# A change to a kernel

A Trainium2 kernel in raw Bass. Each change is traced through the code before it is run; then its result is given, and at the end why.

## The inputs

The reference program's inputs, by name, type and shape:

~~~text
x: float32 [8, 128, 128]
cond_1024: float32 [8, 128]
fside_Bx1x1024x16_0: float32 [8, 1, 128, 16]
L0_cond_router_W: float32 [256, 8]
L0_cond_router_bias: float32 [8]
L0_cond_w1: float32 [128, 256]
L0_cond_w3: float32 [128, 256]
L0_cond_w2: float32 [256, 128]
L0_cond_W1e: float32 [8, 128, 128]
L0_cond_W2e: float32 [8, 128, 128]
L0_ffn_router_w: float32 [8, 128]
L0_ffn_w1: float32 [128, 1536]
L0_ffn_w2: float32 [1536, 128]
L1_cond_W_z: float32 [128, 128]
L1_cond_U_z: float32 [128, 128]
L1_cond_C_z: float32 [128, 128]
L1_cond_b_z: float32 [128]
L1_cond_W_r: float32 [128, 128]
L1_cond_U_r: float32 [128, 128]
L1_cond_C_r: float32 [128, 128]
L1_cond_b_r: float32 [128]
L1_cond_W: float32 [128, 128]
L1_cond_U: float32 [128, 128]
L1_cond_C: float32 [128, 128]
L1_cond_b: float32 [128]
L1_ffn_W1: float32 [8, 128, 512]
L1_ffn_b1: float32 [8, 512]
L1_ffn_W2: float32 [8, 512, 128]
L1_ffn_b2: float32 [8, 128]
L1_ffn_gate_w: float32 [128, 8]
L1_ffn_gate_b: float32 [8]
L1_ffn_temperature: float32 []
L2_cond_W: float32 [128, 128]
L2_cond_fc_bias: float32 [128]
L2_ffn_gate_w: float32 [128, 8]
L2_ffn_gate_b: float32 [8]
L2_ffn_w1: float32 [8, 128, 512]
L2_ffn_b1: float32 [8, 512]
L2_ffn_w2: float32 [8, 512, 128]
L2_ffn_b2: float32 [8, 128]
L3_cond_Wx: float32 [128, 128]
L3_cond_Wh: float32 [128, 128]
L3_cond_b: float32 [128]
L3_ffn_P_w: float32 [64, 128]
L3_ffn_U1: float32 [12, 64]
L3_ffn_U2: float32 [12, 64]
L3_ffn_U3: float32 [12, 64]
L3_ffn_W1: float32 [12, 512, 128]
L3_ffn_W2: float32 [12, 128, 512]
L3_ffn_b2: float32 [12, 128]
~~~

## The kernel

This version passes the check below. Parts that the changes do not touch are left out, as marked.

~~~python
from contextlib import ExitStack
import concourse.bass as bass
from concourse import mybir
F32 = mybir.dt.float32
F32R = mybir.dt.float32r
ALU = mybir.AluOpType
ACT = mybir.ActivationFunctionType
AX = mybir.AxisListType
P = 128
B, T, D = 8, 128, 128
CT = 32
CHUNKS = T // CT
N = CT * B
TILES = N // P
E = 8
E3 = 12
NR3 = 3
F = 512
Q = F // P
# ... lines 20 to 36 left out
def layer_units(stream, k, first=0, last=LU):
# ... lines 38 to 47 left out
SIG_SLOT = [AT["C", 5, k] + 5 for k in range(CHUNKS)]
SIG_SLOT[2] = AT["C", 5, CHUNKS - 1] + 1
SIG_LATE = SIG_SLOT[1]
GELU_AGAIN = AT["F", 5, 1]
W1_SLOTS = [AT[stream, i, k] for k in (1, 2) for stream, i in zip("AAABBB", (7, 10, 13, 6, 7, 10))]
# ... lines 53 to 59 stand in the diff
    return u[0] in "CF" and u[:2] != ("C", 0) or u[0] in "AB" and u[1] in SET_ENDS
DOWNS = [n for n, u in enumerate(UNITS) if fills_y(u)]
# ... lines 62 to 73 left out
    return [2 * (n - C3), 2 * (n - C3) + 1] if C3 <= n < C3 + CT else []
L3_SCORE, L3_DW = [C3 + CT // 2 + i for i in (0, 8)]
# ... lines 76 to 82 stand in the diff
    stream, i, k = unit(n)
# ... lines 84 to 91 stand in the diff
    names += [("zp", unit(n - 3)[2])] if unit(n - 3)[:2] == ("A", LU - 1) else []
    names += [("mid", 3)] if n == MID_SLOT + 4 else []
# ... lines 94 to 106 left out
def m_of(*name):
    return M_PRO + X.index(name)
# ... lines 109 to 111 left out
def routed(l, k):
    return 2 * k + l + 1 + ((l, k) == (1, CHUNKS - 1))
def at(start, n):
    return slice(start, start + n)
def made_by_act(n):
    return sum(stream in "FAB" or stream == "C" and i > 1 for stream, i, c in UNITS[:n + 1])
class OwnOrder:
    def __init__(self, engine, sem):
        self.engine, self.sem, self.n = engine, sem, 0
# ... lines 121 to 124 left out
def adaln_ffn_program(nc, a, out):
    with ExitStack() as ctx:
        def sb(name, shape, dtype=F32, scope=ctx):
            return scope.enter_context(nc.sbuf_tensor(name, shape, dtype))
        def parts(name, shape):
            return sb(name + "_hi", shape, F32R), sb(name + "_lo", shape, F32R)
        def psum(name):
            return ctx.enter_context(nc.psum_tensor(name, [P, 512], F32))
        def sem(name):
            return ctx.enter_context(nc.semaphore(name))
        ident = sb("ident", [P, P])
        sel_pair = sb("sel_pair", [P, N], F32R)
        rank_mask = sb("rank_mask", [P, B])
        earlier = sb("earlier", [P, E3, E3])
# ... lines 139 to 145 stand in the diff
        l3_b2 = sb("l3_b2", [P, D])
        condT = sb("condT", [D, B])
        bc = sb("bc", [P, 3 * E + 1])
        inv_temp = sb("inv_temp", [P, 1])
        b1T = sb("b1T", [P, 2 * E * Q])
# ... lines 151 to 161 left out
        product = sb("product", [P, 2 * N])
# ... lines 163 to 166 left out
        x1 = sb("x1", [P, T * B])
# ... lines 168 to 186 left out
        with ExitStack() as raw:
            stage = sb("stage", [P, E3 * F], scope=raw)
            l3_up_turned = sb("l3_up_turned", [P, E3, F], scope=raw)
# ... lines 190 to 208 left out
        with ExitStack() as early:
            l0_up = sb("l0_up", [P, E, P], scope=early)
            l0_dn = sb("l0_dn", [P, E, D], scope=early)
            l0_w13 = sb("l0_w13", [P, 2, 2 * P], scope=early)
            l0_w2 = sb("l0_w2", [P, 2, D], scope=early)
# ... lines 214 to 220 stand in the diff
            gru_w = sb("gru_w", [P, 3, D], scope=early)
            gru_u = sb("gru_u", [P, 3, D], scope=early)
            pair_bias = sb("pair_bias", [40, 4 * D], scope=early)
            gru_c = sb("gru_c", [P, 3 * D], scope=early)
            l0f_rw_in = sb("l0f_rw_in", [E, D], scope=early)
# ... lines 226 to 246 left out
        gap = sb("gap", [P, NG])
        table = sb("table", [P, 1])
# ... lines 249 to 255 stand in the diff
        mix2 = sb("mix2", [P, TILES, E3])
        top = sb("top", [P, E])
# ... lines 258 to 266 stand in the diff
            return t[:, :, :].rearrange("p e n -> p (e n)")
        def mix_places(l, c):
# ... lines 269 to 277 left out
        def mix_of(l, c, e, experts):
            for place, n in mix_places(l, c):
                if e < n:
                    return place.rearrange("p (i e t) -> p e i t", i=TILES, e=n)[:, at(e, experts), :, :]
                e -= n
# ... lines 283 to 288 left out
        Y = [psum("Y0"), psum("Y1")]
# ... lines 290 to 297 left out
        ld_bias, third_ready = sem("ld_bias"), sem("third_ready")
# ... lines 299 to 302 left out
        y_full, y_free = sem("y_full"), sem("y_free")
        m_full, m_free = sem("m_full"), sem("m_free")
        e_full, ga_full, gd_full = sem("e_full"), sem("ga_full"), sem("gd_full")
        l3_hid = sem("l3_hid")
        set_up = sem("set_up")
        l0_sig, silu_done = sem("l0_sig"), sem("silu_done")
# ... lines 309 to 315 stand in the diff
        mix_loaded = [sem(f"mix_loaded_{group}") for group in range(3)]
        summed = (sem("l1_summed"), sem("l2_summed"))
# ... lines 318 to 324 stand in the diff
        relu_done = sem("relu_done")
        rnn_pre, rnn_h = sem("rnn_pre"), sem("rnn_h")
# ... lines 327 to 339 left out
        small_loads = [
# ... lines 341 to 344 left out
            (cond_pair[32:40, :], a["cond_1024"]),
            (pair_bias[:, 0:D], a["L1_cond_b_z"].unsqueeze(0).to_broadcast([40, D])),
            (pair_bias[:, D:2 * D], a["L1_cond_b_r"].unsqueeze(0).to_broadcast([40, D])),
            (pair_bias[:, 2 * D:3 * D], a["L1_cond_b"].unsqueeze(0).to_broadcast([40, D])),
            (pair_bias[:, 3 * D:], a["L2_cond_fc_bias"].unsqueeze(0).to_broadcast([40, D])),
# ... lines 350 to 356 stand in the diff
            (l3_u_in[0:E3, :], a["L3_ffn_U1"]),
            (l3_u_in[E3:2 * E3, :], a["L3_ffn_U2"]),
            (l3_u_in[2 * E3:, :], a["L3_ffn_U3"]),
        ]
        late_loads = [(gru_w[:, g, :], a["L1_cond_W" + suffix]) for g, suffix in enumerate(("_z", "_r", ""))]
        late_loads += [(gru_u[:, g, :], a["L1_cond_U" + suffix]) for g, suffix in enumerate(("_z", "_r", ""))]
        late_loads += [
            (gate_w[:, 0, :], a["L1_ffn_gate_w"]),
            (gate_w[:, 1, :], a["L2_ffn_gate_w"]),
            (rnn_b[:, :], a["L3_cond_b"].unsqueeze(1)),
# ... lines 367 to 377 stand in the diff
        def bank_of(*name):
            return M[m_of(*name) % 2]
        block = ctx.enter_context(nc.Block())
        @block.sync
        def _(sp):
            x_by_step = a["x"].rearrange("b t d -> t b d")
            sp.dma_start(x_in[0:CT, :, :], x_by_step[0:CT, :, :]).then_inc(ld_x[0], 16)
            sp.dma_start(x_in[CT:T, :, :], x_by_step[CT:T, :, :]).then_inc(ld_x[1], 16)
            for dst, src in first_loads:
                sp.dma_start(dst, src).then_inc(ld_first, 16)
            sp.dma_start(l0_up[:, :, :], a["L0_cond_W1e"].rearrange("e c h -> c e h")).then_inc(ld_l0, 16)
            sp.dma_start(l0_w2[:, :, :], a["L0_cond_w2"].rearrange("(q p) d -> p q d", p=P)).then_inc(ld_l0, 16)
            sp.dma_start(l0_dn[:, :, :], a["L0_cond_W2e"].rearrange("e h c -> h e c")).then_inc(ld_l0, 16)
            sp.dma_start(l0f_up[:, :], a["L0_ffn_w1"]).then_inc(ld_l0f, 16)
# ... lines 392 to 398 stand in the diff
                sp.dma_start(dst, src).then_inc(ld_bias, 16)
            def load_pair(slot, to, source, pair, signal):
                sp.wait_ge(u_full, slot)
                sp.dma_start(to, source[:, at(2 * pair, 2)]).then_inc(signal, 16)
# ... lines 403 to 413 left out
            for b in range(W1_LOADS):
                sp.wait_ge(u_full, PACE[4] + 3 * b)
                sp.dma_start(stage[at(b * 32, 32), :].rearrange("p (j d) -> p j d", d=32),
                             a["L3_ffn_W1"].rearrange("e (j p) d -> p (e j) d", p=32)[:, :, at(b * 32, 32)]).then_inc(ld_w1, 16)
            def store_mix(l, c):
                done = MIXES.index((l, c)) + 1
                sp.wait_ge(mix_ready, done)
# ... lines 421 to 423 left out
            def load_mix(l, c, pieces=range(E)):
                done = MIXES.index((l, c)) + 1
                sp.wait_ge(mix_stored, 16 * (P // 32) * done)
                e = 0
                for piece, (place, experts) in enumerate(mix_places(l, c)):
                    if piece in pieces:
                        sp.dma_start(place.rearrange("p (i n) -> p i n", i=TILES),
                                     dmix[done - 1, :, at(e, experts), :].rearrange("i e n -> i (e n)").unsqueeze(0)
                                     .to_broadcast([P, TILES, experts * P])).then_inc(mix_loaded[min(piece, 2)], 16)
                    e += experts
            def load_w2(third, first):
                for b in range(W2_LOADS):
                    sp.wait_ge(u_full, first + b)
# ... lines 437 to 445 left out
            def store_spread(c):
                sp.wait_ge(comb_ready, 2 * CHUNKS + c + (c > 0))
# ... lines 448 to 450 left out
            def load_spread(c):
                sp.wait_ge(dw_stored, 16 * (P // 32) * (c + 1))
                if c:
                    sp.wait_ge(weighted_full, c * (E3 // 2))
                else:
                    sp.wait_ge(summed[0], CHUNKS)
                    sp.wait_ge(summed[1], CHUNKS - 1)
                sp.dma_start(l3_bc[:, :, :].rearrange("p e n -> p (e n)"),
                             dw1[c, :, :, :].rearrange("i e n -> (i e n)").unsqueeze(0).to_broadcast([P, N * E3])).then_inc(dw_loaded, 16)
# ... lines 460 to 464 left out
            for c in range(CHUNKS):
# ... lines 466 to 468 left out
                for i in range(TILES):
                    last = (c, i) == (CHUNKS - 1, TILES - 1)
                    sp.wait_ge(y_free, Y0_L3 + c * Y_L3 + (i + 1) * E3 // 4 + last)
# ... lines 472 to 474 left out
            sp.wait_ge(out_done, (CHUNKS * B - P // CT // 2) * 16)
            sp.wait_ge(out_last, P // CT // 2 * 16)
        @block.gpsimd
        def _(pool):
            own = OwnOrder(pool, pool_own)
# ... lines 480 to 488 stand in the diff
            own(pool.memset(earlier[:, :, :], 1.0))
            pool.memset(ones_row[:, :], 1.0).then_inc(consts, 1)
            own(pool.memset(sel_pair[:, :].bitcast(F32), 0.0))
            pool.memset(pair_w[:, :].bitcast(F32), 0.0).then_inc(zeros, 1)
# ... lines 493 to 510 left out
            def add(out, in0, in1):
# ... lines 512 to 516 left out
            own(nc.gpsimd.tensor_tensor(out=least, in0=least, in1=earlier[:, 0:E, 0:E].unsqueeze(1).to_broadcast([P, g, E, E]),
                                        op=ALU.mult))
            own(nc.gpsimd.tensor_tensor(out=both, in0=least, in1=least.rearrange("p g a b -> p g b a"), op=ALU.subtract))
            own(add(least[:, :, :, 0:4], both[:, :, :, 0:4], both[:, :, :, 4:8]))
# ... lines 521 to 527 stand in the diff
                                    op=ALU.subtract).then_inc(pair_ready, 1)
            pool.wait_ge(pair_ready, 1)
            pool.wait_ge(ld_late, 16 * LATE)
            nc.gpsimd.tensor_scalar(gru_u[:, 2, :], gru_u[:, 2, :], 0.5, None, ALU.mult).then_inc(gru_scaled, 1)
            pool.wait_ge(gru_scaled, 1)
            def gru_keep_of(step):
                h = h_states[:, at((step - 1) % CT * B, B)]
                if step:
                    pool.wait_ge(gru_h, step)
                pool.wait_ge(gru_gates, 2 * step + 2)
# ... lines 538 to 557 stand in the diff
            def scaled_low(c, j):
                pool.wait_ge(scaled_hi, c * (E3 // 2) + j + 1)
# ... lines 560 to 562 left out
                nc.gpsimd.tensor_tensor(out=scaled[1][:, 2 * j:2 * j + 2, :].rearrange("p e n -> p (e n)"),
                                        in0=source[:, j % 2, :],
                                        in1=scaled[0][:, 2 * j:2 * j + 2, :].rearrange("p e n -> p (e n)"),
                                        op=ALU.subtract).then_inc(scaled_all, 1)
            def hidden_low(c, half):
                pool.wait_ge(l3_hid_hi, 2 * c + half + 1)
                nc.gpsimd.tensor_tensor(out=hid3[1][:, half, :], in0=gated[:, half, :], in1=hid3[0][:, half, :],
                                        op=ALU.subtract).then_inc(l3_hid_all, 1)
# ... lines 571 to 580 left out
        def _(sc):
# ... lines 582 to 588 left out
            sc.wait_ge(zeros, 1)
            load_small(small_loads[:9])
            def sigmoid_c():
                sc.wait_ge(m_free, M_PRO)
                nc.scalar.activation(sig_a[:, 0:T * B // P * E], score[:, 0:T * B // P * E], ACT.Sigmoid).then_inc(l0_sig, 1)
            def mid_copies(n):
                if n == MID_SLOT + 1:
                    m = bank_of("mid", 0)
                    sc.wait_ge(m_full, m_of("mid", 0) + 1)
                    nc.scalar.activation(l2_uT[:, :], m[:, 0:P], ACT.Copy)
                    nc.scalar.activation(l2_wT[:, :], m[:, P:2 * P], ACT.Copy).then_inc(m_free, 1)
                if n == MID_SLOT + 2:
                    m = bank_of("mid", 2)
# ... lines 602 to 607 stand in the diff
                    sc.wait_ge(m_free, m_of("mid", 3))
                    nc.scalar.activation(l3_sT[:, :], bank_of("mid", 3)[:, 0:NR3 * E3], ACT.Copy).then_inc(m_free, 1)
# ... lines 610 to 643 left out
            def sigmoid_l0(n):
                if n in SIG_SLOT:
                    sc.wait_ge(m_free, m_of("logits", SIG_SLOT.index(n)) + 1)
# ... lines 647 to 663 left out
            def scaled_first_high(j):
                sc.wait_ge(weighted_full, j + 1)
                sc.wait_ge(u_full, AT["B", 2 * j + 1, CHUNKS - 1] + 1)
                nc.scalar.activation(scaled[0][:, 2 * j:2 * j + 2, :].rearrange("p e n -> p (e n)"), l3_weighted[:, j % 2, :],
                                     ACT.Copy).then_inc(scaled_hi, 1)
# ... lines 669 to 763 left out
        def _(dve):
            own = OwnOrder(dve, dve_own)
            v = nc.vector
            def tt(out, in0, in1, op):
                return v.tensor_tensor(out=out, in0=in0, in1=in1, op=op)
# ... lines 769 to 772 left out
            def stt(out, in0, scalar, in1, op0, op1):
                return v.scalar_tensor_tensor(out=out, in0=in0, scalar=scalar, in1=in1, op0=op0, op1=op1)
            def grp(t, g, n):
                return t[:, 0:g * n].rearrange("p (g n) -> p g n", g=g)
            def over(t, g, n):
                return t[:, 0:g].unsqueeze(2).to_broadcast([P, g, n])
            def by_tile(bank):
# ... lines 780 to 838 left out
            def split_l1(step):
# ... lines 840 to 845 left out
                cols = at(half * (N // 2), N // 2)
# ... lines 847 to 875 left out
            def route_c(tiles, parts):
                g = len(tiles)
                cols, den_c, okay_c = at(tiles[0] * E, g * E), den[:, at(tiles[0], g)], okay[:, at(tiles[0], g)]
# ... lines 879 to 934 left out
            def finish(n):
                stream, i, k = unit(n)
                if (stream, i) == ("C", 0):
                    dve.wait_ge(e_full, k + 1)
                    stt(silu[:, :], act[:, :], 1.0, U[n % 2][:, :], ALU.add, ALU.mult).then_inc(silu_done, 1)
                if (stream, i) == ("C", 1):
                    dve.wait_ge(u_full, n + 1)
                    dve.wait_ge(silu_done, k + 1)
                    stt(gated[:, n % 4, :], silu[:, :], 0.5, U[n % 2][:, :], ALU.mult, ALU.mult).then_inc(gd_full, 1)
            def add_l0(n, part):
# ... lines 945 to 948 left out
                if (stream, i) == ("C", 1):
                    if part == 0:
                        dve.wait_ge(y_full, j + 1)
                        v.tensor_copy(acc_a[:, :, :], by_tile(Y[j % 2])).then_inc(y_free, 1)
                        dve.wait_ge(y_free, j + 1)
# ... lines 954 to 960 left out
            def taken(*name):
                dve.wait_ge(m_full, m_of(*name) + 1)
                return bank_of(*name)
            def later_set_up():
                m = taken("mid", 1)
                dve.wait_ge(m_free, m_of("mid", 0) + 1)
                tt(pair_bias[:, 0:3 * D], pair_bias[:, 0:3 * D], m[0:40, 0:3 * D], ALU.add).then_inc(m_free, 1)
            def take_sums(n):
# ... lines 969 to 971 left out
                if (stream, i, k) == ("C", 5, 0):
                    dve.wait_ge(m_free, m_of("mid", 2) + 1)
                if (stream, i, k) == ("C", 5, 1):
                    dve.wait_ge(m_free, m_of("mid", 3) + 1)
                if (stream, i) == ("C", 5):
                    ts(c0[k % 2][:, :], taken("c", k)[:, 0:N], 1.0 / 3.0, ALU.mult).then_inc(m_free, 1)
                if (stream, i) == ("F", 5):
                    tt(x1[:, at(k * N, N)], xT[:, at(k * N, N)], taken("f", k)[:, 0:N], ALU.add).then_inc(m_free, 1)
                stream, i, k = unit(n - 5)
                if (stream, i) == ("C", 5):
                    v.tensor_copy(score[:, 0:S], taken("logits", k)[:, 0:S]).then_inc(m_free, 1)
            def turn_w1(n):
                if n in W1_SLOTS:
# ... lines 985 to 991 stand in the diff
                    e = W1_SLOTS.index(n - 2)
                    dve.wait_ge(w1_hi, e + 1)
                    tt(l3_up[1][:, e, :], l3_up_turned[:, e, :], l3_up[0][:, e, :], ALU.subtract).then_inc(w1_split, 1)
            def w2_low(e):
                dve.wait_ge(w2_hi, e + 1)
                tt(l3_dn[1][:, e, :, :], l3_dn_turned[:, e, :, :], l3_dn[0][:, e, :, :], ALU.subtract).then_inc(w2_split, 1)
# ... lines 998 to 1006 left out
            def route_f_quarter(n, quarter):
                for k, slot in enumerate(SIG_SLOT):
                    place = 4 * (n - slot - 1) + quarter - 1
# ... lines 1010 to 1013 left out
                    if place in (3, 4):
                        rank_mask_top(TILES, E, (cmp_a, cmp_b), parts=(place - 3,))
                    if place in (5, 6, 7):
                        f_router_weights(k, (place - 5,))
            def chunk_of(t, k):
                return t[:, at(k * N, N)]
# ... lines 1020 to 1031 stand in the diff
                l, x = int(stream == "B"), chunk_of(x1, k)
                ends = i == LU - 1
                ins = tt(chunk_of(x3, k) if ends and l else x, x, product[:, at(part * N, N)], ALU.add)
# ... lines 1035 to 1042 left out
                add_weighed(n, 1)
            def add_layer(n, lags):
# ... lines 1045 to 1057 stand in the diff
            def routing_scores(l, k):
                bank = taken(f"logits{l}", k)
                tt(grp(score, TILES, E), grp(bank, TILES, E),
                   bc[:, (1 + l) * E:(2 + l) * E].unsqueeze(1).to_broadcast([P, TILES, E]), ALU.add).then_inc(m_free, 1)
                dve.wait_ge(m_free, m_of(f"logits{l}", k) + 1)
# ... lines 1063 to 1065 left out
            def layer_sums(n):
                stream, i, k = unit(n - 3)
                if (stream, i) == ("A", LU - 1):
                    tt(z1m[:, :].rearrange("p (t b) -> p t b", b=B), taken("zp", k)[:, N:].rearrange("p (t b) -> p t b", b=B),
                       rank_mask[:, 0:B].unsqueeze(1).to_broadcast([P, CT, B]), ALU.mult).then_inc(z_scaled, 1)
                stream, i, k = unit(n - 4)
# ... lines 1072 to 1085 stand in the diff
                          turned[:, :, :].unsqueeze(2).to_broadcast([P, TILES, P // 32, 32]),
                          group_mask[:, :].unsqueeze(1).unsqueeze(3).to_broadcast([P, TILES, P // 32, 32]), ALU.mult)
            def turn_mix(l, k):
                done = MIXES.index((l, k))
                dve.wait_ge(comb_ready, routed(l, k))
                if done:
                    dve.wait_ge(mix_stored, 16 * (P // 32) * done)
# ... lines 1093 to 1099 stand in the diff
                        if back == 0:
                            routing_scores(l, k)
                        slow = (l, k) == (0, 0)
                        if back == 1:
# ... lines 1104 to 1106 left out
                        if back == 2 + slow:
                            rank_mask_top(TILES, E, (cmp_a, cmp_b))
                        if back == 3:
                            softmax_terms(routed(l, k), TILES, E)
# ... lines 1111 to 1119 stand in the diff
                              h3[:, at(c * N + B, N)].rearrange("p (t b) -> p b t", b=B)).then_inc(l3_ready, 1)
            def l3_residual(c):
# ... lines 1122 to 1125 left out
            def l3_scores(idx, bank):
                dve.wait_ge(m_full, idx + 1)
                v.tensor_copy(R3[0][:, :], bank[:, 0:GR * E3]).then_inc(m_free, 1)
                dve.wait_ge(m_free, idx + 1)
# ... lines 1130 to 1134 left out
            def l3_weights(c):
                dve.wait_ge(comb_ready, 2 * CHUNKS + c + (c > 0))
                turn_weights(third[:, :, :], third_turned, dwT_third).then_inc(third_ready, 1)
# ... lines 1138 to 1146 left out
            def l3_scale_first(j):
# ... lines 1148 to 1151 left out
                tt(l3_weighted[:, j % 2, :].rearrange("p (e i t) -> p e i t", e=2, i=TILES), bc_of(j), twice(l3_in), ALU.mult).then_inc(weighted_full, 1)
            def l3_low_first(j):
                dve.wait_ge(scaled_hi, j + 1)
                dve.wait_ge(y_full, filled_by("B", 2 * j + 1, CHUNKS - 1) + 1)
                tt(scaled[1][:, 2 * j:2 * j + 2, :].rearrange("p e n -> p (e n)"), l3_weighted[:, j % 2, :],
                   scaled[0][:, 2 * j:2 * j + 2, :].rearrange("p e n -> p (e n)"), ALU.subtract).then_inc(scaled_odd, 1)
# ... lines 1158 to 1200 left out
            for n in range(A_START, SLOTS):
# ... lines 1202 to 1215 left out
                for part in range(0 if later else 2, 4):
                    add_l0(n - 3, part)
                layer_sums(n)
# ... lines 1219 to 1225 stand in the diff
            def l3_scale(c, j):
                done = c * (E3 // 2) + j
# ... lines 1228 to 1230 left out
                tt(weighted[:, j % 2, :].rearrange("p (e i t) -> p e i t", e=2, i=TILES), bc_of(j), twice(l3_in), ALU.mult).then_inc(weighted_full, 1)
# ... lines 1232 to 1234 left out
            def l3(c, route_next):
# ... lines 1236 to 1248 left out
                dve.wait_ge(m_full, sums + 1)
                if c:
                    dve.wait_ge(out_done, c * (B * 16))
                v.tensor_copy(acc_a[:, :, :], by_tile(M[0])).then_inc(m_free, 1)
                dve.wait_ge(m_free, sums + 1)
# ... lines 1254 to 1256 left out
                for j, (i, e0, count) in enumerate(down_groups(c)):
                    dve.wait_ge(y_full, y0 + j + 1)
                    for e4 in range(count):
# ... lines 1260 to 1264 left out
                        else:
                            ins.then_inc(y_free, 1)
                            dve.wait_ge(y_free, y0 + j + 1)
# ... lines 1268 to 1275 left out
        def _(pe):
# ... lines 1277 to 1284 left out
            def tmm(out, lhsT, rhs, start=True, stop=True, shared=False):
                cols = lhsT.shape[-1]
                if width == whole:
                    return mm(out, lhsT, rhs, start, stop, shared)
                for col in range(0, cols, width):
                    part = at(col, min(width, cols - col))
                    last = mm(out[part, :], lhsT[:, part], rhs, start, stop, shared)
                return last
# ... lines 1293 to 1302 left out
            def wait_m(idx):
                pe.wait_ge(m_free, idx - 1)
            def transpose_tiles(bank, acc):
                for i in range(TILES):
                    last = turn(bank[:, i * P:(i + 1) * P], acc[:, i, :])
                last.then_inc(m_full, 1)
# ... lines 1309 to 1324 left out
            def router_c():
# ... lines 1326 to 1329 left out
                tmm(M[0][:, 64:64 + E], l0f_rw_in[:, :], ident[0:E, 0:E]).then_inc(m_full, 1)
# ... lines 1331 to 1336 left out
                last.then_inc(m_full, 1)
            def bank(*name):
                wait_m(m_of(*name))
                return bank_of(*name)
            def later_set_up():
# ... lines 1342 to 1344 left out
                turn(m[:, P:2 * P], l2_w_in[:, :]).then_inc(m_full, 1)
                m = bank("mid", 1)
                pe.wait_ge(set_up, 2)
# ... lines 1348 to 1354 stand in the diff
                m = bank("mid", 3)
                tmm(m[:, 0:NR3 * E3], l3_p_in[:, :], l3_uT[:, :]).then_inc(m_full, 1)
            def gru_inputs(chunk):
                for g, bank in ((0, ZR[:, 0:N]), (1, HH[:, 0:N]), (2, HH[:, N:2 * N])):
                    tmm(bank, pair_w[:, g * D:(g + 1) * D].bitcast(F32), sel_pair[:, :].bitcast(F32), g != 2, False, True)
                    tmm(bank, gru_w[:, g, :], x1[:, at(chunk * N, N)], False, False, True)
            def gru_gates_of(step):
                if step == 0:
                    pe.wait_ge(gru_scaled, 1)
                else:
                    pe.wait_ge(gru_h, step)
                if step == 0:
                    pe.wait_ge(pair_ready, 1)
                if step % CT == 0:
                    pe.wait_ge(m_free, m_of("f", step // CT) + 1)
                    gru_inputs(step // CT)
                h = h_states[:, at((step - 1) % CT * B, B)]
                for g in (1, 0):
                    tmm((ZR, HH)[g][:, at(step % CT * B, B)], gru_u[:, g, :], h, False, False, True).then_inc(gru_zr, 1)
            def gru_cand_of(step):
                pe.wait_ge(gru_rh, step + 1)
                tmm(HH[:, at(N + step % CT * B, B)], gru_u[:, 2, :], rh[:, :], False, False, True).then_inc(gru_hh, 1)
# ... lines 1377 to 1381 left out
            def rnn_step(step, product):
                if step:
                    pe.wait_ge(rnn_h, step)
                product(ZR[:, at(step % CT * B, B)], rnn_w[:, 1, :], h3[:, at(step * B, B)], False, False, True).then_inc(rnn_pre, 1)
# ... lines 1386 to 1393 left out
            def project(n, halves=(0, 1)):
# ... lines 1395 to 1399 left out
                for h in halves:
                    u = U[n % 2][:, h * N:(h + 1) * N]
                    if stream in "AB":
                        cols = at((2 * i + h) % Q * P, P)
# ... lines 1404 to 1431 left out
            def down_layer(n):
                stream, i, k = unit(n)
                j = filled_by(stream, i, k)
                cols = at(i // 2 % 2 * N if i < 12 else 0, N)
# ... lines 1436 to 1447 left out
            def fill_y(n):
                j = DOWNS.index(n + 1)
                pe.wait_ge(y_free, j - 1)
                tmm(Y[j % 2][:, 0:P], ident[:, :], ident[:, :])
            def down(n, halves=(0, 1)):
# ... lines 1453 to 1463 left out
                if 0 in halves:
                    wait_hidden(n)
                    if j >= 2:
                        pe.wait_ge(y_free, j - 1)
# ... lines 1468 to 1481 left out
            def logits(n):
# ... lines 1483 to 1488 left out
                else:
                    pe.wait_ge(m_free, m_of("zp", k) + 1)
# ... lines 1491 to 1493 left out
                last.then_inc(m_full, 1)
            def sums_l0(n):
                stream, i, k = unit(n - 4)
                if (stream, i) == ("C", 5):
                    pe.wait_ge(y_free, DOWNS.index(n - 4) + 1)
                    transpose_tiles(bank("c", k), acc_a)
                if (stream, i) == ("F", 5):
                    pe.wait_ge(y_free, DOWNS.index(n - 4) + 1)
                    transpose_tiles(bank("f", k), acc_b)
                stream, i, k = unit(n - 5)
                if (stream, i) == ("C", 5):
                    pe.wait_ge(m_free, m_of("c", k) + 1)
                    m = bank("logits", k)
# ... lines 1507 to 1523 stand in the diff
                    pe.wait_ge(z_scaled, k + 1)
                    tmm(bank_of("zp", k)[:, 0:N], l2_uT[:, :], z1m[:, :], False, True, True).then_inc(pre_full, 1)
            def l2_inner(n):
                if unit(n - 3)[:2] == ("A", LU - 1):
# ... lines 1528 to 1532 left out
                    tmm(m[:, N:], l2_v[:, :], x, False, True, True).then_inc(m_full, 1)
            def idle(*_):
                pass
            def l3_scores(c, idx, bank, product):
# ... lines 1537 to 1540 left out
                last.then_inc(m_full, 1)
# ... lines 1542 to 1569 left out
            for n in range(A_START, SLOTS):
# ... lines 1571 to 1577 left out
                for step in rnn[:1]:
                    if step % CT == 0:
# ... lines 1580 to 1586 stand in the diff
                    rnn_step(step, tmm)
                l2_inner(n)
                l3_first(n)
            def l3(c, step, route_next):
# ... lines 1591 to 1603 left out
                    if n == 8 and route_next:
                        l3_scores(c + 1, m0, M[1], mm)
# ... lines 1606 to 1611 stand in the diff
                last.then_inc(m_full, 1)
                n = 0
                for j, (i, e0, count) in enumerate(down_groups(c)):
                    pe.wait_ge(y_free, y0 + j - 1)
                    if c == i == 0:
                        pe.wait_ge(w2_split, e0 + count)
                    for q in range(2 * Q):
                        hid, w = (hid3[0], (0, 1)) if q < Q else (hid3[1], (0,))
                        if j == 0 and q % 2 == 0:
                            pe.wait_ge(l3_hid_hi if q < Q else l3_hid_all, 2 * c + q % Q // 2 + 1)
# ... lines 1622 to 1659 left out
~~~

## The check

Each version is built for the chip and then run in the instruction-level simulator with its race detector on. The run must end, and the outputs must be finite and agree with the reference within bounds. A version can fail by a data race, a semaphore race, a deadlock, NaN or inf, wrong values, a read of memory that it has not written, or a refusal by the build. The simulator fills memory that was never written with NaN and refuses most reads of bytes that still belong to an earlier tile.

## Change 1, to the kernel above

~~~diff
--- before.py
+++ after.py
@@ -53,7 +53,6 @@
 SETS = {0: 2, 4: 2, 8: 2, 12: 1, 14: 1}
 SET_ENDS = [i + 2 * experts - 1 for i, experts in SETS.items()]
 SET_EXPERTS = {i + 2 * experts - 1: experts for i, experts in SETS.items()}
-BIAS_LAG = 7
 def unit(n):
     return UNITS[n] if 0 <= n < len(UNITS) else ("", 0, 0)
 def fills_y(u):
@@ -76,7 +75,6 @@
 W2_SLOTS = [C3 + CT // 2 + i for i in (-4, -3, -2, -1, 6, 7, 8, 9, 10, 11, 12, 13)]
 POOL_FIRST = [0, 1, 2, 4]
 W2_LATE = 6
-B2_STEP = 12
 L3_WIDE = 8
 AHEAD = [C3 + CT - 3 + j for j in range(E3 // 2)]
 def x_early(n):
@@ -84,8 +82,7 @@
     return [("logits0", k)] if (stream, i) == ("A", 0) else [("logits1", k)] if (stream, i) == ("B", 0) else []
 def x_mid(n):
     names = [(name, unit(n - lag)[2]) for name, lag, place in (
-        ("c", 4, ("C", 5)), ("f", 4, ("F", 5)), ("logits", 5, ("C", 5)), ("sum0", BIAS_LAG, ("A", 0)),
-        ("sum1", BIAS_LAG, ("B", 0))) if unit(n - lag)[:2] == place]
+        ("c", 4, ("C", 5)), ("f", 4, ("F", 5)), ("logits", 5, ("C", 5))) if unit(n - lag)[:2] == place]
     return names
 def x_late(n):
     names = [("mid", m) for m in range(3) if n == MID_SLOT + m // 2]
@@ -139,7 +136,7 @@
         limits = sb("limits", [P, E + E3])
         rows = sb("rows", [1, 3 * E + 1])
         rnn_b = sb("rnn_b", [D, 1])
-        b2 = [sb(f"l{l}_b2", [P, D], F32R) for l in (1, 2)]
+        b2T = sb("b2T", [P, 2 * E])
         gate_w = sb("gate_w", [P, 2, E])
         l2_v = sb("l2_v", [P, B * R])
         rnn_w = sb("rnn_w", [P, 2, D])
@@ -214,7 +211,7 @@
             silu = sb("silu", [P, 512], scope=early)
             act = sb("act", [P, 512], scope=early)
             cond_pair = sb("cond_pair", [40, D], scope=early)
-            b1_in = sb("b1_in", [2 * E * Q, P], scope=early)
+            b1_in = sb("b1_in", [2 * E * Q + 2 * E, P], scope=early)
             relu = sb("relu", [P, 2, 512], scope=early)
             l0f_up = sb("l0f_up", [P, 12 * P], scope=early)
             l0f_dn = sb("l0f_dn", [P, 12, D], scope=early)
@@ -249,7 +246,6 @@
         comb = sb("comb", [P, NG])
         comb_x = sb("comb_x", [P, T * B // P * E])
         mix, mix_turned = sb("mix", [P, 32]), sb("mix_turned", [P, 32])
-        comb_turned = sb("comb_turned", [P, TILES, 32])
         group_mask = sb("group_mask", [P, P // 32])
         comb_b = sb("comb_b", [P, TILES * E])
         comb_f = [comb_b, sb("comb_odd", [P, TILES * E])]
@@ -258,9 +254,6 @@
         den = sb("den", [P, E])
         okay = sb("okay", [P, E])
         R12 = [score, sig_a, sig_b, rank, mask, gap, top, den]
-        combT_a = sb("combT_a", [P, N], F32R)
-        combT_b = sb("combT_b", [P, N], F32R)
-        mix_parts = sb("mix_parts", [P, TILES, 32], F32R)
         pair_w = sb("pair_w", [P, 4 * D], F32R)
         dmix = nc.dram_tensor("dmix", (2 * CHUNKS, TILES, E, P), F32, kind="Internal").ap()
         def flat(t):
@@ -309,7 +302,7 @@
         gru_zr, gru_gates, gru_rh = sem("gru_zr"), sem("gru_gates"), sem("gru_rh")
         gru_hh, gru_cand, gru_h, gru_keep = sem("gru_hh"), sem("gru_cand"), sem("gru_h"), sem("gru_keep")
         l1_split, z_scaled, pre_full, l2_gelu = sem("l1_split"), sem("z_scaled"), sem("pre_full"), sem("l2_gelu")
-        pair_ready, gru_scaled, b2_ready = sem("pair_ready"), sem("gru_scaled"), sem("b2_ready")
+        pair_ready, gru_scaled = sem("pair_ready"), sem("gru_scaled")
         w1_turned, w1_hi, w1_split, w2_hi = sem("w1_turned"), sem("w1_hi"), sem("w1_split"), sem("w2_hi")
         w2_turned, w2_split = sem("w2_turned"), sem("w2_split")
         mix_ready, mix_stored = sem("mix_ready"), sem("mix_stored")
@@ -318,7 +311,6 @@
         zeros, scaled_odd = sem("zeros"), sem("scaled_odd")
         ge_made, ranked_c = sem("ge_made"), sem("ranked_c")
         soft_gap, soft_tanh, comb_ready = sem("soft_gap"), sem("soft_tanh"), sem("comb_ready")
-        combT_ready = sem("combT_ready")
         dw_stored, dw_loaded, weighted_full = sem("dw_stored"), sem("dw_loaded"), sem("weighted_full")
         scaled_hi, scaled_all = sem("scaled_hi"), sem("scaled_all")
         l3_hid_hi, l3_hid_all = sem("l3_hid_hi"), sem("l3_hid_all")
@@ -350,7 +342,9 @@
             (l2_v[:, :].rearrange("i (b r) -> i b r", b=B), a["fside_Bx1x1024x16_0"].rearrange("b o i r -> (o i) b r")),
             (l2_w_in[:, :], a["L2_cond_W"]),
             (b1_in[0:E * Q, :], a["L1_ffn_b1"].rearrange("e (q p) -> (e q) p", p=P)),
-            (b1_in[E * Q:, :], a["L2_ffn_b1"].rearrange("e (q p) -> (e q) p", p=P)),
+            (b1_in[at(E * Q, E * Q), :], a["L2_ffn_b1"].rearrange("e (q p) -> (e q) p", p=P)),
+            (b1_in[at(2 * E * Q, E), :], a["L1_ffn_b2"]),
+            (b1_in[at(2 * E * Q + E, E), :], a["L2_ffn_b2"]),
             (l3_p_in[:, :], a["L3_ffn_P_w"]),
         ]
         address_loads = [
@@ -367,11 +361,7 @@
             (rnn_w[:, 0, :], a["L3_cond_Wx"]),
             (rnn_w[:, 1, :], a["L3_cond_Wh"]),
         ]
-        def b2_raw(l, part, parts=1):
-            return l3_up_turned[:, l, part * D:(part + parts) * D]
-        bias_loads = [(b2_raw(l, part // 2)[at(32 * b + part * E, E), :], a[f"L{l + 1}_ffn_b2"])
-                      for l in range(2) for b in range(P // 32) for part in range(3)]
-        bias_loads += [(l3_b2[at(32 * b, E3), :], a["L3_ffn_b2"]) for b in range(P // 32)]
+        bias_loads = [(l3_b2[at(32 * b, E3), :], a["L3_ffn_b2"]) for b in range(P // 32)]
         FIRST, SMALL, LATE = len(first_loads), len(small_loads) + len(address_loads), len(late_loads)
         def low_of(j):
             return (scaled_all, POOL_FIRST.index(j) + 1) if j in POOL_FIRST else (scaled_odd, (j - 1) // 2)
@@ -392,7 +382,7 @@
             sp.dma_start(l0f_dn[:, :, :], a["L0_ffn_w2"].rearrange("(q p) d -> p q d", p=P)).then_inc(ld_l0f, 16)
             for dst, src in address_loads:
                 sp.dma_start(dst, src).then_inc(ld_small, 16)
-            sp.wait_ge(zeros, 5)
+            sp.wait_ge(zeros, 2)
             for dst, src in late_loads:
                 sp.dma_start(dst, src).then_inc(ld_late, 16)
             for dst, src in bias_loads:
@@ -480,9 +470,8 @@
             own(pool.memset(ident[:, :], 0.0))
             pool.affine_select(out=ident[:, :], in_=ident[:, :], compare_op=ALU.not_equal, fill=1.0,
                                base=0, pattern=[[-1, P]], channel_multiplier=1).then_inc(ident_made, 1)
-            for t in (cond_pair[:, :], b2_raw(0, 0, 2), b2_raw(1, 0, 2), l3_b2[:, :]):
+            for t in (cond_pair[:, :], l3_b2[:, :]):
                 pool.memset(t, 0.0).then_inc(zeros, 1)
-            pool.memset(mix_parts[:, :, :].bitcast(F32), 0.0).then_inc(zeros, 1)
             own(pool.memset(rank_mask[:, :], 1.0 / (D * R)))
             own(pool.memset(group_mask[:, :], 1.0))
             own(pool.memset(mix[:, :], 0.0))
@@ -521,7 +510,7 @@
             own(add(both[:, :, :, 0:2], least[:, :, :, 0:2], least[:, :, :, 2:4]))
             add(rank[:, at(TILES * E, g * E)].rearrange("p (g a) -> p g a", g=g), both[:, :, :, 0], both[:, :, :, 1]).then_inc(ranked_c, 1)
             pool.wait_ge(m_free, m_of("mid", 1) + 1)
-            pool.wait_ge(zeros, 6)
+            pool.wait_ge(zeros, 3)
             own(nc.gpsimd.tensor_tensor(out=pair_bias[:, 3 * D:], in0=pair_bias[:, 3 * D:], in1=cond_pair[:, :], op=ALU.add))
             own(nc.gpsimd.tensor_copy(pair_w[0:40, :], pair_bias[:, :]))
             nc.gpsimd.tensor_tensor(out=pair_w[32:40, :], in0=pair_bias[32:40, :], in1=pair_w[32:40, :],
@@ -538,20 +527,8 @@
                 nc.gpsimd.tensor_scalar(z_part, zr_s[:, 0, :], 0.5, 0.5, ALU.mult, ALU.add)
                 own(nc.gpsimd.tensor_scalar(zh[:, :], zr_s[:, 0, :], -0.5, 0.5, ALU.mult, ALU.add))
                 nc.gpsimd.tensor_tensor(out=keep, in0=zh[:, :], in1=h, op=ALU.mult).then_inc(gru_keep, 1)
-            def b2_part(l, part):
-                if (l, part) == (0, 0):
-                    pool.wait_ge(ld_bias, 16 * len(bias_loads))
-                rounded = [b2_raw(l, 2 + side).bitcast(F32R) for side in range(2)]
-                if part < 2:
-                    own(nc.gpsimd.tensor_copy(rounded[part], b2_raw(l, part)))
-                if part == 2:
-                    own(nc.gpsimd.tensor_tensor(out=b2_raw(l, 1), in0=b2_raw(l, 1), in1=rounded[1].bitcast(F32), op=ALU.subtract))
-                if part == 3:
-                    nc.gpsimd.tensor_tensor(out=b2[l][:, :], in0=rounded[0].bitcast(F32), in1=b2_raw(l, 1), op=ALU.add).then_inc(b2_ready, 1)
             for step in range(T):
                 gru_keep_of(step)
-                if B2_STEP <= step < B2_STEP + 8:
-                    b2_part((step - B2_STEP) // 4, (step - B2_STEP) % 4)
             pool.wait_ge(y_full, DOWNS.index(AT["F", 5, CHUNKS - 1]) + 1)
             for t in (spread[:, :], third[:, :, :]):
                 pool.memset(t, 0.0).then_inc(l3_consts, 1)
@@ -602,6 +579,7 @@
                     sc.wait_ge(m_full, m_of("mid", 2) + 1)
                     sc.wait_ge(m_free, m_of("mid", 1) + 1)
                     nc.scalar.activation(b1T[:, :], m[:, 0:2 * E * Q], ACT.Copy)
+                    nc.scalar.activation(b2T[:, :], m[:, at(2 * E * Q, 2 * E)], ACT.Copy)
                     nc.scalar.activation(l3_uT[:, :], m[0:DA, 256:256 + NR3 * E3], ACT.Copy).then_inc(m_free, 1)
                 if n == MID_SLOT + 5:
                     sc.wait_ge(m_full, m_of("mid", 3) + 1)
@@ -985,7 +963,6 @@
                     e = W1_SLOTS.index(n)
                     if e == 0:
                         dve.wait_ge(ld_w1, 16 * W1_LOADS)
-                        dve.wait_ge(b2_ready, 2)
                     v.transpose(l3_up_turned[:, e, :].rearrange("p (q b f) -> p b q f", q=Q, f=32),
                                 stage[:, at(e * F, F)].rearrange("p (b q f) -> p b q f", q=Q, f=32)).then_inc(w1_turned, 1)
                 if n - 2 in W1_SLOTS:
@@ -1020,12 +997,14 @@
             def weigh(n):
                 stream, i, k = unit(n)
                 l, j, first = int(stream == "B"), DOWNS.index(n), i // 2 + 1 - SET_EXPERTS[i]
-                cols = slice(0, SET_EXPERTS[i] * N)
                 if first <= 4:
                     dve.wait_ge(mix_loaded[first // 2], 16 * mix_loads(l, k, first // 2))
                 dve.wait_ge(y_full, j + 1)
-                by_expert = [t[:, cols].rearrange("p (e i t) -> p e i t", i=TILES, t=P) for t in (product, Y[j % 2])]
-                tt(by_expert[0], by_expert[1], mix_of(l, k, first, SET_EXPERTS[i]), ALU.mult).then_inc(y_free, 1)
+                for e in range(SET_EXPERTS[i]):
+                    by_tile = [t[:, at(e * N, N)].rearrange("p (i t) -> p i t", i=TILES) for t in (product, Y[j % 2])]
+                    last = stt(by_tile[0], by_tile[1], b2T[:, at(l * E + first + e, 1)],
+                               mix_of(l, k, first + e, 1)[:, 0, :, :], ALU.add, ALU.mult)
+                last.then_inc(y_free, 1)
                 dve.wait_ge(y_free, j + 1)
             def add_weighed(n, part):
                 stream, i, k = unit(n)
@@ -1045,13 +1024,6 @@
                 for i, lag, step in lags:
                     if unit(n - lag)[0] in ("A", "B") and unit(n - lag)[1] == i:
                         step(n - lag)
-            def add_bias(n):
-                for l, stream in enumerate("AB"):
-                    if unit(n - BIAS_LAG)[:2] == (stream, 0):
-                        k = unit(n - BIAS_LAG)[2]
-                        x = chunk_of(x1, k)
-                        tt(x, x, taken(f"sum{l}", k)[:, 0:N], ALU.add).then_inc(m_free, 1)
-                        dve.wait_ge(m_free, m_of(f"sum{l}", k) + 1)
             ADDS = [(3, 5, weigh), (3, 6, add_first), (3, 7, add_second), (7, 4, weigh), (7, 5, add_first), (7, 6, add_second),
                     (11, 3, weigh), (11, 4, add_first), (11, 5, add_second), (13, 3, weigh), (13, 4, add_first)]
             LAST_ADDS = [(LU - 1, 3, weigh), (LU - 1, 3, add_first)]
@@ -1072,14 +1044,6 @@
                 if (stream, i) == ("A", LU - 1):
                     dve.wait_ge(l2_gelu, k + 1)
                     v.tensor_copy(l2_x[:, :], l2_in[:, :]).then_inc(m_free, 1)
-            def split_weights(l, k):
-                dve.wait_ge(comb_ready, routed(l, k))
-                exact = grp(mix, TILES, E)
-                parts = mix_parts[:, :, :].rearrange("p i (s e) -> p i s e", e=E)
-                if (l, k) == (0, 0):
-                    dve.wait_ge(zeros, 5)
-                own(v.tensor_copy(parts[:, :, 0:3:2, :], exact.unsqueeze(2).to_broadcast([P, TILES, 2, E])))
-                own(tt(parts[:, :, 1, :], exact, parts[:, :, 0, :], ALU.subtract))
             def turn_weights(weights, turned, on_groups):
                 own(v.transpose(turned[:, :, :].rearrange("p i t -> p (i t)"), weights.rearrange("p i t -> p (i t)")))
                 return tt(on_groups[:, :].rearrange("p (i b t) -> p i b t", i=TILES, t=32),
@@ -1093,7 +1057,7 @@
                 v.transpose(mix_turned[:, :], mix[:, :]).then_inc(mix_ready, 1)
             def routing(n):
                 for l, stream in enumerate("AB"):
-                    for back in (0, 1, 2, 3, 4, 5):
+                    for back in (0, 1, 2, 3, 4):
                         if unit(n - back)[:2] != (stream, 0):
                             continue
                         k = unit(n - back)[2]
@@ -1111,9 +1075,6 @@
                         if back == 4:
                             softmax_combine(TILES, E, mix)
                             turn_mix(l, k)
-                        if back == 5:
-                            split_weights(l, k)
-                            turn_weights(mix_parts[:, :, :].bitcast(F32), comb_turned, (combT_a, combT_b)[l]).then_inc(combT_ready, 1)
             def l3_gather(c):
                 dve.wait_ge(rnn_h, (c + 1) * CT)
                 v.tensor_copy(l3_in.rearrange("p (b t) -> p b t", b=B),
@@ -1219,7 +1180,6 @@
                 routing(n)
                 l3_first(n)
                 add_layer(n, ADDS)
-                add_bias(n)
                 turn_w1(n)
                 turn_w2(n)
                 l3_ahead(n)
@@ -1348,7 +1308,7 @@
                 tmm(m[0:40, 0:3 * D], cond_tok[:, 0:40], gru_c[:, :]).then_inc(m_full, 1)
             def address_set_up():
                 m = bank("mid", 2)
-                tmm(m[:, 0:2 * E * Q], b1_in[:, :], ident[0:2 * E * Q, 0:2 * E * Q])
+                tmm(m[:, 0:2 * E * Q + 2 * E], b1_in[:, :], ident[0:2 * E * Q + 2 * E, 0:2 * E * Q + 2 * E])
                 tmm(m[0:DA, 256:256 + NR3 * E3], l3_u_in[:, :], ident[0:NR3 * E3, 0:NR3 * E3]).then_inc(m_full, 1)
             def score_set_up():
                 pe.wait_ge(m_free, m_of("mid", 2) + 1)
@@ -1507,17 +1467,6 @@
                     for t, x in enumerate(tiles(c0[k % 2])):
                         last = tmm(m[:, t * E:(t + 1) * E], x, l0f_rw[:, :])
                     last.then_inc(m_full, 1)
-            def layer_bias(n):
-                for l, stream in enumerate("AB"):
-                    if unit(n - BIAS_LAG)[:2] == (stream, 0):
-                        k = unit(n - BIAS_LAG)[2]
-                        m = bank(f"sum{l}", k)
-                        pe.wait_ge(combT_ready, 2 * k + l + 1)
-                        if k == 0:
-                            pe.wait_ge(b2_ready, l + 1)
-                        if (l, k) == (0, 0):
-                            pe.wait_ge(ld_bias, 16 * len(bias_loads))
-                        tmm(m[:, 0:N], b2[l][:, :].bitcast(F32), (combT_a, combT_b)[l][:, :].bitcast(F32)).then_inc(m_full, 1)
             def l2_pre(n):
                 if unit(n - 4)[:2] == ("A", LU - 1):
                     k = unit(n - 4)[2]
@@ -1580,7 +1529,6 @@
                         rnn_inputs(step // CT, tmm)
                     rnn_step(step, tmm)
                 sums_l0(n)
-                layer_bias(n)
                 l2_pre(n)
                 down(n - 2)
                 for step in rnn[1:]:
@@ -1606,6 +1554,8 @@
                 pe.wait_ge(l3_ready, 2 * c + 2)
                 wait_m(m0 + 1 if route_next else m0)
                 pe.wait_ge(third_ready, c + 1)
+                if c == 0:
+                    pe.wait_ge(ld_bias, 16 * len(bias_loads))
                 for i in range(TILES):
                     mm(M[0][:, i * D:(i + 1) * D], dwT_third[:, i * P:(i + 1) * P], l3_b2[:, :], True, False)
                     last = mm(M[0][:, i * D:(i + 1) * D], x3_c[:, i * P:(i + 1) * P], ident[:, :], False, True)
~~~

### Trace

**Step 1. The diff, in order.**
- `BIAS_LAG` and `B2_STEP` leave, and the names `sum0`/`sum1` leave `x_mid`. This renumbers `X`, `m_of` and the M bank parity.
- `b2` (F32R) leaves; `b2T` [128, 16] arrives.
- `b1_in` goes from 64 to 80 partitions.
- `comb_turned`, `combT_a/b` and `mix_parts` leave, with `b2_ready` and `combT_ready`.
- `small_loads` gains two b2 loads. `bias_loads` shrinks to four `l3_b2` loads.
- `zeros` waits: SP 5 to 2, Pool 6 to 3. Four Pool memsets become two, and the `mix_parts` memset goes.
- Pool's `b2_part` leaves.
- ScalarE copies `m[:, 64:80]` into `b2T`.
- `turn_w1` loses its `b2_ready` wait.
- `weigh` becomes one `stt` per expert. `add_bias`, `split_weights`, routing stage 5 and PE `layer_bias` leave.
- `address_set_up` transposes 80 rows.
- PE `l3` gains an `ld_bias` wait.

**Step 2. Arithmetic.** The old form added the sum over e of mix_e·b2_e to x1. The new form computes (Y + b2)·mix per expert, and the adds accumulate the products. For `i` = 3, 7, 11, `SET_EXPERTS` is 2 and `first` is 0, 2, 4. For `i` = 13 it is 1 and `first` = 6; for 15, `first` = 7. Experts 0 to 7 are each met once. The removed `add_bias` ran for both layers, so nothing is counted twice.

**Step 3. Does the column of Y match the expert?** `down_layer` puts the result at `at(i // 2 % 2 * N if i < 12 else 0, N)`. Units 0-1 give column 0 and 2-3 give 256; units 12 to 15 give 0. `weigh` reads `at(e * N, N)` with e = 0, 1, or 0 alone for single sets. Partitions of Y are features, since the result joins `x1` by feature. A [P, 1] scalar per feature is thus the right axis.

**Step 4. Shapes and operand rules.** `product` and Y slices are [128, 2, 128]. `mix_of(..., 1)[:, 0, :, :]` drops the expert axis and leaves [128, 2, 128]. The old call sliced `at(e, 2)` inside one place, so `first + 1` lies in the same place and the same loaded group. The `stt` has one tensor from PSUM (Y), one from SBUF (mix), and an SBUF pointer scalar. The Trainium skill's PSUM page allows at most one PSUM tensor input and does not count pointer scalars. The SBUF inputs start at partition 0, so the quadrant hazard does not arise.

**Step 5. Contents of `b2T`.** `b1_in` rows 64-71 hold `L1_ffn_b2` [E, D], and 72-79 hold L2's. The product `b1_in.T @ ident[0:80, 0:80]` writes `m[:, 0:80]`. Column 64 + 8l + e is b2 of layer l, expert e. The copy takes `at(64, 16)`, and `weigh` indexes `l * E + first + e`. The next matmul writes from column 256, so no column overlap occurs; both fit the 512-column bank.

**Step 6. Are the two new loads done before PE reads their rows?** `SMALL` is `len(small_loads) + len(address_loads)`, so it grows by two. The printed `load_small(small_loads[:9])` ends before the new entries: `cond_pair[32:40]` and four `pair_bias` entries follow the hidden ones, and the additions stand later. The remaining call and PE's wait are in left-out lines. The diff does not alter them, and the list length is what it carries.

**Step 7. Is `b2T` visible to DVE before the first `weigh`?** ScalarE writes b1T, b2T, then `l3_uT` with `.then_inc(m_free, 1)`. ScalarE is strict FIFO, so that increment follows the b2T write. DVE executes `dve.wait_ge(m_free, m_of("mid", 2) + 1)` at ("C", 5, 0), and the mid 3 wait at ("C", 5, 1). Layer A reads the GRU's states, which need x1 and the F sums, so its first weighing comes after the first wait. The line covers it.

**Step 8. Product and Y release.** For j, the first `stt` reads Y columns 0-255 and the second 256-511; only the second increments `y_free`, once. PE refills the bank on `y_free >= j - 1`. VectorE's queue is strict FIFO, so the second completion stands behind the first. DVE then waits `y_free >= j + 1` before the adds read `product`. The count per fill is still one.

**Step 9. `zeros`.** Pool increments: `cond_pair` 1, `l3_b2` 2, `pair_w` 3. ScalarE waits 1 before loading `cond_pair`. SP waits 2 before `bias_loads` write `l3_b2`. Pool waits 3 before using `cond_pair` and `pair_w`. All targets are reached, and each protects the proper memset.

**Step 10. `l3_b2` on PE.** The old `ld_bias` wait went with `layer_bias`. Its replacement at `c == 0` stands before the matmul reading `l3_b2`. The total is 4 × 16, waited in full by `16 * len(bias_loads)`. Unloaded rows stay zero, ordered through zeros, SP and the DMA.

**Step 11. The M sequence.** Can renumbering deadlock or mispair banks? PE, DVE and ScalarE all use `m_of`. Removing a name leaves the relative order of the others intact, and PE and DVE drop the matching producer and consumer. For Z, S, W, the old W waited for Z; now W waits for the one before Z, which is weaker. A later V waits for Z, which W already waited for. No new cycle appears. Eight entries go (two layers × four chunks), so the fixed `M[0]`/`M[1]` of layer 3 keep their parity.
The `zp` bank accumulates twice before one release. The other bank alone can be taken meanwhile, because the next same-parity entry needs `zp` freed.

**Step 12. Waits lost with removed blocks.** `add_bias` waited on m_full and m_free around x1. The first add now follows `weigh`, which waits for `y_full` and its own `y_free`, so earlier DVE writes of x1 are complete and PE has finished work issued before that down projection. The first x1 write by a layer moves later, not earlier.
`b2_ready` in `turn_w1` guarded Pool's use of `l3_up_turned`; that use is gone. The raw and early scopes may share bytes. `W1_SLOTS` starts at A7 of chunk 1, long after set-up, and `ld_w1` is still awaited. Relative early sizes are unchanged, since `b1_in` only gains partitions.
`split_weights` only read `mix`; `turn_mix` keeps its own `comb_ready` wait.

**Step 13. Space.** About 64 bytes per partition are added, while several KiB go. No limit is approached.

**Step 14. Weighing.** No fault follows from the printed lines. The riskiest new access is DVE's read of `b2T`, closed by `dve.wait_ge(m_free, m_of("mid", 2) + 1)`. What remains is the left-out load wait and aliasing in unseen scopes. The forecast is that the version will pass.

Verdict before the run: it passes the check (chance of passing: 87 in 100).

### Result

The version passed the check. It also gave the right result on a Trainium2 chip.

## Why change 1 passed

A near version failed with a semaphore race:

~~~text
SemaphoreRace: The program ends on core 0 but no engine of the core is ordered after these semaphore increments. Wait for each on core 0 before the program ends (a plain Pool drain also waits for Pool's own DMAs):
  semaphore $111 ld_bias: SP (I-81) (incremented it to 16), SP (I-82) (incremented it to 32), SP (I-83) (incremented it to 48), SP (I-84) (incremented it to 64)
~~~

From that version to this one:

~~~diff
--- before.py
+++ after.py
@@ -76,5 +76,4 @@
 POOL_FIRST = [0, 1, 2, 4]
 W2_LATE = 6
-B2_STEP = 12
 L3_WIDE = 8
 AHEAD = [C3 + CT - 3 + j for j in range(E3 // 2)]
@@ -1556,4 +1555,6 @@
                 wait_m(m0 + 1 if route_next else m0)
                 pe.wait_ge(third_ready, c + 1)
+                if c == 0:
+                    pe.wait_ge(ld_bias, 16 * len(bias_loads))
                 for i in range(TILES):
                     mm(M[0][:, i * D:(i + 1) * D], dwT_third[:, i * P:(i + 1) * P], l3_b2[:, :], True, False)
~~~

The change folds the expert bias into the weighing, `(Y + b2) * mix`, and removes the separate bias product. The removed blocks also held both printed waits on `ld_bias`, in Pool's `b2_part` and in PE's `layer_bias`. SP still issues four DMAs into `l3_b2`, each with `.then_inc(ld_bias, 16)`, so the replacement wait was the easiest thing to lose.

This version has `if c == 0: pe.wait_ge(ld_bias, 16 * len(bias_loads))`, a wait for 4 × 16 = 64. It stands before the first matmul that reads `l3_b2`. It orders PE after every increment, and the data after the full count, which the Trainium skill's DMA page requires before data counts as landed.

The near version differs in behaviour only by this wait; `B2_STEP` is an unused constant. Its message lists SP's increments to 16, 32, 48 and 64 on `ld_bias`, with no engine ordered after them at the program's end. That rule, that some engine must be ordered after each DMA increment before the end, comes from the message. Without the wait, the read of `l3_b2` has no printed wait on `ld_bias` before it. The message does not report that pair, so a stale read there is not shown.

The bias arithmetic is sound too: each of the eight experts is weighed once, with its own `b2T` column.

The trace in hindsight. Step 10 decided it: it found that `layer_bias` took PE's wait away and that the new one at `c == 0` covers 4 × 16 before `l3_b2` is read. It did not mention the other removed `ld_bias` wait, in `b2_part`, nor the end-of-program rule that the near run enforces.

Recounted: 80 rows in `b1_in`, 16 columns in `b2T`, eight M entries removed, 64 bytes added against 3,584 removed.

Steps 3, 4, 6, 11 and 12 rest partly on left-out lines (`down_layer`, `mix_places`, PE's load wait, layer 3's M indices, the scopes). The pass settles the doubts of steps 6 and 12 for the simulator, and the chip gave the right result in its run.

To carry over. When a removed block holds the waits on a DMA semaphore that surviving loads still increment, check that a full-count wait remains before the first read of the loaded bytes, and that some engine is ordered after every increment before the program ends.
